# A change to a kernel

A Trainium2 kernel in raw Bass. Each change is traced through the code before it is run; then its result is given, and at the end why.

## The inputs

From the reference program:

~~~python
kernel_name = 'mk_hybrid_d1_jaxref_r4_891d67'
~~~

The reference program's inputs, by name, type and shape:

~~~text
L0_attn_a_x: float32 [8, 512, 256]
L0_attn_a_w_qkv: float32 [256, 3072]
L0_attn_a_w_out: float32 [1024, 256]
L0_attn_a_b_out: float32 [256]
L0_attn_b_w_aq: float32 [256, 8, 128]
L0_attn_b_w_ak: float32 [256, 8, 128]
L0_attn_b_w_av: float32 [256, 8, 128]
L0_attn_b_w_ao: float32 [8, 128, 256]
L0_ffn_norm_w: float32 [256]
L0_ffn_gate_w: float32 [8, 256]
L0_ffn_gate_b: float32 [8]
L0_ffn_mlp1_w: float32 [8, 512, 256]
L0_ffn_mlp1_b: float32 [8, 512]
L0_ffn_mlp2_w: float32 [8, 256, 256]
L0_ffn_mlp2_b: float32 [8, 256]
~~~

## The kernel

This version passes the check below. Parts that the changes do not touch are left out, as marked.

~~~python
from contextlib import ExitStack
import numpy as np
import concourse.bass as bass
from concourse import mybir
F32 = mybir.dt.float32
F32R = mybir.dt.float32r
I32 = mybir.dt.int32
U32 = mybir.dt.uint32
ALU = mybir.AluOpType
ACT = mybir.ActivationFunctionType
AX = mybir.AxisListType.X
NB, N, D = 8, 512, 256
TT = N // 128
NT = NB * TT
NU = NB * 8
# ... lines 16 to 36 left out
def program(nc, T):
    ctx = ExitStack()
    def sem(name):
        return ctx.enter_context(nc.semaphore(name))
    def dram(name, shape):
        return nc.dram_tensor(name, shape, F32).ap()
    with ctx:
# ... lines 44 to 85 left out
        on = sb("on", [128, NSP], F32R)
# ... lines 87 to 104 left out
        d_cst, v_mh, d_gw = sem("d_cst"), sem("v_mh"), sem("d_gw")
        d_wo = sem("d_wo")
        d_w1s, p_w1, d_w1o, d_w, d_w2 = (sem(n) for n in ("d_w1s", "p_w1", "d_w1o", "d_w", "d_w2"))
        r_ms, r_rk, r_op, r_sl, r_c = (sem(n) for n in ("r_ms", "r_rk", "r_op", "r_sl", "r_c"))
        d_sc, d_z, r_cn, r_tab, r_et, r_sel = (sem(n) for n in ("d_sc", "d_z", "r_cn", "r_tab", "r_et", "r_sel"))
        d_id, r_val, r_st, r_ls = (sem(n) for n in ("d_id", "r_val", "r_st", "r_ls"))
        d_g, f_x = [sem(f"d_g{i}") for i in range(4)], sem("f_x")
        a_whi, v_wlo = sem("a_whi"), sem("v_wlo")
        d_st = [sem(f"d_st{i}") for i in range(8)]
        d_b0, a_bh, v_bl, d_b1 = sem("d_b0"), sem("a_bh"), sem("v_bl"), sem("d_b1")
        class Phase:
            def __init__(self, s, nx):
                self.m_x, self.m_qk, self.m_v, self.m_s = (sem(n + s) for n in ("m_x", "m_qk", "m_v", "m_s"))
                self.m_t, self.m_o, self.m_y = (sem(n + s) for n in ("m_t", "m_o", "m_y"))
                self.m_h, self.m_lg = sem("m_h" + s), sem("m_lg" + s)
                self.a_xT, self.a_q, self.a_exp, self.a_pt = (sem(n + s) for n in ("a_xT", "a_q", "a_exp", "a_pt"))
                self.a_o = sem("a_o" + s)
                self.n_p = sem("n_p" + s)
                self.a_h, self.a_hT, self.a_ev = (sem(n + s) for n in ("a_h", "a_hT", "a_ev"))
                self.v_xT, self.v_mx, self.v_rc = (sem(n + s) for n in ("v_xT", "v_mx", "v_rc"))
                self.v_x1 = sem("v_x1" + s)
                self.v_st = [sem("v_st0" + s), sem("v_st1" + s)]
                self.v_xn, self.v_xl, self.v_lg = (sem(n + s) for n in ("v_xn", "v_xl", "v_lg"))
                self.v_top, self.v_w = sem("v_top" + s), sem("v_w" + s)
                self.p_rs = [sem("p_rs0" + s), sem("p_rs1" + s)]
                self.p_r2, self.p_xs = sem("p_r2" + s), sem("p_xs" + s)
                self.d_x = [sem(f"d_x{i}{s}") for i in range(nx)]
                self.d_h, self.d_r = sem("d_h" + s), sem("d_r" + s)
# ... lines 133 to 182 left out
        def route(e, q, ph, bt, piece):
# ... lines 184 to 202 left out
            else:
                e.wait_ge(r_op, 2 * s + 2)
                if s:
                    e.wait_ge(d_sc, 128 * s)
                e.tensor_copy(dI[:], dF[:]).then_inc(r_sl, 1)
        def put_ids(e, ph, bt, n):
            s = NB * ph + bt
            t, j = divmod(n, 2)
# ... lines 211 to 217 left out
            e.indirect_dma_start(slotD[ph], bass.IndirectOffsetOnAxis(ap=dI[:, t, j:j + 1], axis=0), cst[:, col:col + 1],
                                 None).then_inc(d_sc, 16)
        Gs = []
        def gather(e, ph, q, a):
            if a == 0:
                e.wait_ge(r_ls, 4 * ph + 2)
                e.wait_ge(q.d_h, 16 * K1)
                e.wait_ge(q.p_xs, NB - 2)
# ... lines 226 to 233 left out
        def fetch_ids(e, ph, k):
            e.wait_ge(d_sc, 128 * (NB * ph + (K1, NB)[k]))
# ... lines 236 to 309 left out
            elif piece == 15:
                e.wait_ge(r_tab, b + 13)
                e.tensor_tensor(dt[:], dt[:], tk[:, 0:E], ALU.subtract).then_inc(r_tab, 1)
        def pick(e, ph, k):
            n = (L1, L2)[k]
            e.wait_ge(r_sel, 2 * ph + k + 1)
            e.wait_ge(d_id, 16 * (2 * ph + k + 1))
            for h in range(2):
                i = e.matmul(bank[7][:, 64:64 + n], idT[:, h], Sel[:, h, 0:n], start=h == 0, stop=h == 1)
            i.then_inc(r_val, 1)
        def places(e, ph, k, piece):
            n, off, b = (L1, L2)[k], (0, L1)[k], 4 * (2 * ph + k)
            v, w = ls[:, 0, 0:n], ls[:, 1, 0:n]
            if piece == 0:
                e.wait_ge(r_val, 2 * ph + k + 1)
                e.tensor_copy(v, bank[7][:, 64:64 + n]).then_inc(r_st, 1)
            elif piece == 1:
                e.wait_ge(r_st, b + 1)
                e.tensor_scalar(pl[:, 0, 0:n], v, float(NT * 128), float(NT * 128), ALU.is_gt, ALU.mult).then_inc(r_st, 1)
            elif piece == 2:
                e.scalar_tensor_tensor(pl[:, 1, 0:n], v, 0.0, cst[:, C_PAD + off:C_PAD + off + n], ALU.is_equal,
                                       ALU.mult).then_inc(r_st, 1)
            elif piece == 3:
                e.tensor_scalar(w, v, -1.0, 0.0, ALU.add, ALU.max).then_inc(r_st, 1)
            elif piece == 4:
                e.wait_ge(r_st, b + 4)
                e.tensor_tensor(idx[:, off:off + n], w, pl[:, 0, 0:n], ALU.subtract).then_inc(r_ls, 1)
            else:
                e.scalar_tensor_tensor(place[:, off:off + n], v, -1.0, pl[:, 1, 0:n], ALU.add, ALU.add).then_inc(r_ls, 1)
        def attention_a():
            c = ExitStack()
            def b(name, shape, dt=F32):
                return sb(f"{name}_0", shape, dt, c)
            q = Phase("", 3)
            v_q, v_v, p_kd, p_xb, v_kz = (sem(n) for n in ("v_q", "v_v", "p_kd", "p_xb", "v_kz"))
            v_z, v_gw, v_w1 = sem("v_z"), sem("v_gw"), sem("v_w1")
            d_tab, p_qs = sem("d_tab"), sem("p_qs")
            with c:
                Wh = b("Wh", [128, 2, 3072], F32R)
                Wl = b("Wl", [128, 2, 3072], F32R)
                reach(PB + 64 * 1024, "gap_0", c)
                W1h = W1A[:].rearrange("p x k n -> p x (k n)")
                xTh = b("xTh", [128, 2, 2, 512], F32R)
                xTl = b("xTl", [128, 2, 2, 512], F32R)
                QS, KS = (b(f"q{i}", [128, 2, 2, 512], F32R) for i in range(2))
                KL = b("q2", [128, 2, 2, 512], F32R)
                V = b("V", [128, 2, TT, 512])
                P = b("P", [128, 3, WIDE])
                PT = b("PT", [128, 2, WIDE])
                OT = b("OT", [128, 8, 512])
                tab = b("tab", [128, 512])
                q.spare = nc.sbuf_base + 2 * TT * D * 4
                X = b("X", [128, 3, TT, D])
                xn = b("xn", [128, TT, D])
                mn, rs, rc = (b(n, [128, 3, 4]) for n in ("mn", "rs", "rc"))
                sts, mvs, ves, rstds, hh, ss, r2, lg, v8, i8, if8, dv = gate_buffers(b)
                hT = stage
                def turned(bt, kc):
                    return 2 * bt + kc + 1
                def score(h, t):
                    o = bank[2 + (3 * h + min(3 - t, 2)) % 2]
                    return o[:, 256:384] if t == 0 else o[:, 0:(t + 1) * 128]
                def v_bank(g, t):
                    if g == 0:
                        return t % 2
                    return 1 if g % 2 and t == 3 else 7
                def flip(h, part):
                    return 3 * h + part
                def halves(u, j):
                    return 4 * u + 2 * j + 2
                def tensor(e):
# ... lines 381 to 393 left out
                    def proj_qk(u, j):
                        bt, p = divmod(u, 8)
# ... lines 396 to 401 left out
                        if j and u > 5 and u % 8 == 6:
                            e.wait_ge(v_v, u + 2)
                        elif u == 0:
                            e.wait_ge(v_v, 3 + j)
                        else:
                            e.wait_ge(v_q, halves(u - 1, j))
# ... lines 408 to 414 left out
                    def proj_v(g, t):
                        bt, half = divmod(g, 2)
# ... lines 417 to 422 left out
                        if g == 0 and t > 1:
                            e.wait_ge(v_v, t - 1)
                        elif g and v_bank(g, t) == 1:
                            e.wait_ge(v_q, halves(4 * g + 1, 1))
                        elif g and t:
                            e.wait_ge(v_v, 4 * g + t)
                        elif g % 2:
                            if bt + 1 < NB:
                                e.wait_ge(q.v_xT, turned(bt + 1, 1))
                            else:
                                e.wait_ge(r_tab, 1)
                        elif g > 2:
                            e.wait_ge(r_op, 2 * bt - 3)
                        elif g:
                            e.wait_ge(v_v, 4 * g - 1)
                        o, ts = bank[v_bank(g, t)][:], slice(t * 128, (t + 1) * 128)
                        for kc in range(2):
                            h, l = Wh[:, kc, c0:c0 + 512], Wl[:, kc, c0:c0 + 512]
                            e.matmul(o, xTh[:, bt % 2, kc, ts], h, start=kc == 0, stop=False)
                            e.matmul(o, xTh[:, bt % 2, kc, ts], l, start=False, stop=False)
                            i = e.matmul(o, xTl[:, bt % 2, kc, ts], h, start=False, stop=kc == 1)
                        i.then_inc(q.m_v, 1)
                    def scores(h, t):
                        u, hl = divmod(h, 2)
                        k = u % 2
                        w = (t + 1) * 128
                        ts = slice(t * 128, w)
                        o = score(h, t)
                        if h == 0 and t == 3:
                            e.wait_ge(v_kz, 2)
                        if t == 3 and hl == 0:
                            e.wait_ge(q.a_q, halves(u, 1))
                            e.wait_ge(v_q, halves(u, 1))
                            e.wait_ge(p_kd, 2 * u + 2)
                        if t == 3 and h:
                            e.wait_ge(q.v_mx, 4 * h - 2)
                        elif t == 2 and h:
                            e.wait_ge(q.v_mx, 4 * h)
                        elif t == 1:
                            e.wait_ge(q.v_mx, 4 * h + 1)
                        e.matmul(o, QS[:, k, hl, ts], KS[:, k, hl, 0:w], start=True, stop=False)
                        i = e.matmul(o, QS[:, k, hl, ts], KL[:, k, hl, 0:w], start=False, stop=True)
                        if t != 1:
                            i.then_inc(q.m_s, 1)
                    def turn_p(h, part):
                        n = flip(h, part)
                        o = bank[4 + n % 2]
                        if part == 0:
                            e.wait_ge(q.n_p, h + 1)
                        if n > 1:
                            e.wait_ge(q.a_pt, n - 1)
                        at = 0
                        for cc in PARTS[part]:
                            for t in range(cc, TT):
                                i = e.transpose(o[:, at:at + 128],
                                                P[:, h % 3, OFF[t] + cc * 128:OFF[t] + cc * 128 + 128], ident)
                                at += 128
                        i.then_inc(q.m_t, 1)
                    def attend(u):
                        g = u // 4
                        e.wait_ge(q.a_pt, 6 * u + 6)
                        if u % 4 == 0:
                            e.wait_ge(v_v, 4 * g + 4)
                        if u:
                            e.wait_ge(q.a_o, u)
                        for cc in range(TT):
                            w = 512 - cc * 128
# ... lines 490 to 494 left out
                    def outproj(bt, half):
                        if half:
                            e.wait_ge(q.v_x1, 2 * bt + 1)
                        else:
# ... lines 499 to 504 left out
                            else:
                                e.wait_ge(v_v, 8 * bt + 12)
# ... lines 507 to 515 left out
                    def gate_turn(bt, kc):
                        e.wait_ge(q.a_h, bt + 1)
                        if kc == 0:
                            e.wait_ge(q.v_x1, 2 * bt + 2)
                            e.wait_ge(q.v_xT, turned(min(bt + 2, NB - 1), 1))
                            if bt < NB - 1:
                                e.wait_ge(v_v, 8 * bt + 15)
# ... lines 523 to 547 left out
                    for u in range(NU):
                        bt, p = divmod(u, 8)
                        nx = bt + 1 < NB
                        for hl in range(2):
                            h = 2 * u + hl
                            if h + 2 < 2 * NU:
# ... lines 554 to 563 left out
                            if u + 2 + hl < NU:
# ... lines 565 to 578 left out
                                e.wait_ge(q.v_lg, bt)
                                if bt == NB - 1:
                                    e.wait_ge(r_st, 1)
                                rank(e, 0, bt - 1)
                            if p == 3 and bt and hl:
                                if bt == NB - 1:
                                    e.wait_ge(r_tab, 1)
                                gate_turn(bt - 1, 0)
                            if p == 4 and bt and hl == 0:
                                gate_turn(bt - 1, 1)
                        if p == 4 and bt:
                            gate_logits(bt - 1)
                        attend(u)
                    return outproj, gate_turn, gate_logits
                def scalar(e):
                    def split(n):
                        cn, kc = SPLIT[n]
                        cs = slice(cn * 512, (cn + 1) * 512)
                        if cn < 2:
                            e.wait_ge(p_qs, (0, 1, 6, 7).index(n) + 1)
                        else:
                            e.wait_ge(d_st[n % 8], 16 * (n // 8) + 16)
                        e.copy(Wh[:, kc, cs], OT[:, n % 8]).then_inc(a_whi, 1)
                    def x_high(bt, kc):
                        e.wait_ge(q.m_x, turned(bt, kc))
                        if bt > 1 and kc == 0:
                            e.wait_ge(q.m_qk, 16 * bt - 16)
                            e.wait_ge(q.m_v, 8 * bt - 8)
                        e.copy(xTh[:, bt % 2, kc], bank[7][:]).then_inc(q.a_xT, 1)
                    def high(u, j):
                        e.wait_ge(q.m_qk, 2 * u + j + 1)
                        if u > 1:
                            e.wait_ge(q.m_s, 6 * u - 6)
                            if j:
                                e.wait_ge(p_kd, 2 * u - 2)
                        for hl in range(2):
                            own = slice(64 * hl, 64 * hl + 64)
                            e.copy((QS, KS)[j][own, u % 2, hl], bank[j][own, :]).then_inc(q.a_q, 1)
                    def exps(h):
                        pb = h % 3
                        e.wait_ge(q.v_mx, 4 * h + 4)
                        if h > 2:
                            e.wait_ge(q.v_rc, h - 2)
                        for t in range(TT):
                            ps = P[:, pb, OFF[t]:OFF[t] + (t + 1) * 128]
                            i = e.activation(ps, ps, ACT.Exp, bias=mn[:, pb, t:t + 1], scale=-1.0,
                                             accum_out=rs[:, pb, t:t + 1])
                        i.then_inc(q.a_exp, 1)
                    def copy_p(h, part):
                        n = flip(h, part)
                        cs = PARTS[part]
                        w = sum((TT - cc) * 128 for cc in cs)
                        e.wait_ge(q.m_t, n + 1)
                        if h > 1 and part == 0:
                            e.wait_ge(q.m_o, h // 2)
                        e.copy(PT[:, h % 2, PTO[cs[0]]:PTO[cs[0]] + w], bank[4 + n % 2][:, 0:w]).then_inc(q.a_pt, 1)
                    def heads(u):
                        e.wait_ge(q.m_o, u + 1)
                        if u == 0:
                            e.wait_ge(v_wlo, 12)
                        if u > 7:
                            e.wait_ge(q.m_y, 2 * (u // 8))
                        e.copy(OT[:, u % 8], bank[6][:]).then_inc(q.a_o, 1)
                    def gate_in(bt):
                        e.wait_ge(q.v_xl, 4 * bt + 4)
                        e.wait_ge(q.p_r2, 5 * bt + 5)
                        if bt:
                            e.wait_ge(q.d_h, 16 * bt)
                            e.wait_ge(q.m_h, 2 * bt)
# ... lines 648 to 676 left out
                    for u in range(NU):
                        bt, p = divmod(u, 8)
                        nx = bt + 1 < NB
                        for hl in range(2):
# ... lines 681 to 688 left out
                            if h + 2 < 2 * NU:
                                exps(h + 2)
                            if u + 2 + hl < NU:
# ... lines 692 to 700 left out
                def vector(e):
                    def split(n):
                        cn, kc = SPLIT[n]
                        cs = slice(cn * 512, (cn + 1) * 512)
# ... lines 705 to 708 left out
                        if t == 0 and w == 0:
                            e.wait_ge(q.d_x[bt % 3], 16 * (bt // 3) + 16)
                        elif t == 0:
                            e.wait_ge(q.v_x1, 2 * bt + 2)
                        e.bn_stats(sts[:, w, t], X[:, bt % 3, t]).then_inc(q.v_st[w], 1)
                    def gather_stats(w, bt):
                        e.wait_ge(q.v_st[w], 5 * bt + 4)
                        for t in range(TT):
                            i = e.bn_aggr(mvs[:, w, t], sts[:, w, t])
                        i.then_inc(q.v_st[w], 1)
                    def normal(w, bt, t):
                        if t == 0:
                            e.wait_ge(q.p_rs[w], 2 * bt + 2)
                            if w == 0 and bt > 2:
                                e.wait_ge(q.d_r, 16 * bt - 32)
                            elif w:
                                e.wait_ge(q.m_x, turned(min(bt + 1, NB - 1), 1))
                                if bt > NB - 3:
                                    e.wait_ge(q.d_r, 16 * bt)
                        e.tensor_scalar(xn[:, t], X[:, bt % 3, t], mvs[:, w, t, 0:1], rstds[:, w, t:t + 1],
                                        ALU.subtract, ALU.mult).then_inc((q.v_xn, q.v_xl)[w], 1)
                    def x_low(bt, kc):
                        e.wait_ge(q.a_xT, turned(bt, kc))
                        e.tensor_tensor(xTl[:, bt % 2, kc], bank[7][:], xTh[:, bt % 2, kc].bitcast(F32),
                                        ALU.subtract).then_inc(q.v_xT, 1)
                    def low(u, j):
                        k = u % 2
                        for hl in range(2):
                            own, other = (slice(64 * i, 64 * i + 64) for i in (hl, 1 - hl))
                            H = (QS, KS)[j][own, k, hl]
                            L = KL[own, k, hl] if j else QS[other, k, hl]
                            e.wait_ge(q.a_q, halves(u, j) - 1 + hl)
                            e.tensor_tensor(L, bank[j][own, :], H.bitcast(F32), ALU.subtract).then_inc(v_q, 1)
                    def v_copy(g, t):
                        e.wait_ge(q.m_v, 4 * g + t + 1)
                        if g > 1 and t == 0:
                            e.wait_ge(q.m_o, 4 * g - 4)
                        e.tensor_copy(V[:, g % 2, t], bank[v_bank(g, t)][:]).then_inc(v_v, 1)
                    def maxima(h, t):
                        pb, w = h % 3, (t + 1) * 128
                        e.wait_ge(q.m_s, 3 * h + min(4 - t, 3))
                        if h > 2 and t == 3:
                            e.wait_ge(q.m_t, flip(h - 3, 3))
                        if h == 0 and t == 3:
                            e.wait_ge(d_tab, 16)
                        e.tensor_tensor_reduce(out=P[:, pb, OFF[t]:OFF[t] + w], in0=score(h, t),
                                               in1=tab[:, 512 - w:512], scale=-SLOPES[h % 16], scalar=3e38, op0=ALU.add,
                                               op1=ALU.min, accum_out=mn[:, pb, t:t + 1]).then_inc(q.v_mx, 1)
                    def invert(h):
                        e.wait_ge(q.a_exp, h + 1)
                        if h > 2:
                            e.wait_ge(q.n_p, h - 2)
                        e.reciprocal(rc[:, h % 3], rs[:, h % 3]).then_inc(q.v_rc, 1)
                    def residual(bt, half):
                        k = bt % 3
                        e.wait_ge(q.m_y, 2 * bt + half + 1)
                        e.wait_ge(p_xb, 4 * bt + 4)
                        xh = X[:, k, 2 * half:2 * half + 2]
                        e.tensor_tensor(xh, bank[7][:].rearrange("p (t d) -> p t d", t=2), xh,
                                        ALU.add).then_inc(q.v_x1, 1)
                    AT_LIST = (15, 16, 17, 22, 23, 24, 25, 26, 27, 28, 33, 34, 35, 36, 37, 38)
                    def gate_norm():
                        e.wait_ge(d_gw, 48)
                        e.tensor_tensor(gw[:], gw[:], nw[:].rearrange("p (k a) -> p k a", a=1).broadcast_to([128, 2, E]),
                                        ALU.mult).then_inc(v_gw, 1)
                    def norm_w1(i):
# ... lines 775 to 777 left out
                    def between(u, s):
                        bt, p = divmod(u, 8)
# ... lines 780 to 801 left out
                            elif at in (60, 61, 62):
                                route(e, q, 0, bt - 1, at - 58)
                        if bt == NB - 1:
                            if at in AT_LIST:
                                listing(e, 0, 0, AT_LIST.index(at))
                            elif at in (55, 56, 57, 58, 59, 60):
                                places(e, 0, 0, at - 55)
                        if bt + 1 < NB:
                            if at in (0, 1, 2, 3):
                                stats(0, bt + 1, at)
                            elif at == 4:
                                gather_stats(0, bt + 1)
                            elif at in (10, 11, 12, 13):
                                normal(0, bt + 1, at - 10)
                    e.memset(mhalf[:], -0.5).then_inc(v_mh, 1)
                    e.memset(idT[:], 0.0).then_inc(v_z, 1)
                    e.memset(KL[64:128, :, 0].bitcast(F32), 0.0).then_inc(v_kz, 1)
                    e.memset(KL[0:64, :, 1].bitcast(F32), 0.0).then_inc(v_kz, 1)
                    e.wait_ge(d_cst, 32)
                    for t in range(TT):
                        stats(0, 0, t)
                    gather_stats(0, 0)
                    for t in range(TT):
                        normal(0, 0, t)
                    x_low(0, 0)
                    x_low(0, 1)
                    for n in range(6):
                        split(n)
                    for t in range(TT):
                        v_copy(0, t)
                    low(0, 0)
                    low(0, 1)
                    low(1, 0)
                    low(1, 1)
                    for h in range(2):
                        for t in (3, 2, 1, 0):
                            maxima(h, t)
                    for n in range(6, 12):
                        split(n)
                    e.wait_ge(a_bh, 1)
                    e.tensor_tensor(bl[:], stage[:, 0, 0:48], bh[:].bitcast(F32), ALU.subtract).then_inc(v_bl, 1)
                    e.memset(ones[:], 1.0)
                    e.memset(Sz[:], 0.0)
                    e.memset(tk[:], 0.0)
                    invert(0)
                    gate_norm()
                    for u in range(NU):
                        bt, p = divmod(u, 8)
                        nx = bt + 1 < NB
                        for hl in range(2):
                            h = 2 * u + hl
                            n = h + 2
                            if n < 2 * NU:
                                for t in (3, 2, 1, 0):
                                    maxima(n, t)
                                    if t == 3:
                                        invert(h + 1)
                                    between(u, 4 * hl + 3 - t)
                            elif hl == 0:
                                invert(h + 1)
                            if u + 2 < NU:
                                low(u + 2, hl)
                            if u % 4 > 1 and u // 4 + 1 < 16:
                                v_copy(u // 4 + 1, 2 * (u % 4 - 2) + hl)
                            if p == 1 and nx:
                                x_low(bt + 1, hl)
                            if p == 0 and bt:
                                residual(bt - 1, hl)
                        if bt == 0:
                            norm_w1(p)
                        between(u, 8)
                        between(u, 9)
                    return residual, stats, gather_stats, normal, (lg, v8, i8, if8, dv)
                def gpsimd(e):
                    def deviation(w, bt):
                        e.wait_ge(q.v_st[w], 5 * bt + 5)
                        e.tensor_scalar(ves[:, w], mvs[:, w, :, 1], 1e-5, None, ALU.add).then_inc(q.p_rs[w], 1)
                        e.wait_ge(q.p_rs[w], 2 * bt + 1)
                        e.tensor_tensor(rstds[:, w], ves[:, w], mhalf[:], ALU.pow).then_inc(q.p_rs[w], 1)
                    def add_bias(bt, t):
                        if t == 0:
                            e.wait_ge(q.v_xn, 4 * bt + 4)
                        e.tensor_tensor(X[:, bt % 3, t], X[:, bt % 3, t], bout[:], ALU.add).then_inc(p_xb, 1)
                    def scale_q(n):
                        e.wait_ge(d_st[n], 16)
                        e.tensor_tensor(OT[:, n], OT[:, n], PT[:, n // 6, 0:512], ALU.mult).then_inc(p_qs, 1)
                    def split_w1(i):
                        k = W1_ORDER[i]
                        raw, H = stage[:].rearrange("p a b -> p (a b)"), W1h[:, k % W1_STAY]
                        e.wait_ge(v_w1, 2 * i + 2)
                        e.tensor_copy(H, raw).then_inc(p_w1, 1)
                        e.wait_ge(p_w1, 2 * i + 1)
                        e.tensor_tensor(raw.bitcast(F32R), raw, H.bitcast(F32), ALU.subtract).then_inc(p_w1, 1)
                    def copy_k(u):
                        bt, p = divmod(u - 2, 8)
                        if u == 0:
                            e.wait_ge(p_xb, 4)
                            e.wait_ge(p_qs, 4)
                        elif p == 1 and bt + 1 < NB:
                            e.wait_ge(q.p_rs[0], 2 * bt + 4)
                        elif p == 2 and bt > 0:
                            e.wait_ge(q.p_r2, 5 * bt)
                        elif p == 4 and bt > 0:
# ... lines 905 to 914 stand in the diff
                            e.wait_ge(q.m_s, 6 * u - 6)
                        for hl in range(2):
                            own, other = (slice(64 * i, 64 * i + 64) for i in (hl, 1 - hl))
                            if u or hl:
                                e.wait_ge(p_kd, 2 * u + hl)
                            if u > 1 and hl == 0:
                                e.wait_ge(q.n_p, 2 * u - 2)
                            e.wait_ge(q.a_q, 4 * u + 3 + hl)
                            e.tensor_copy(KS[other, u % 2, hl], KS[own, u % 2, hl].bitcast(F32)).then_inc(p_kd, 1)
                    def scale(h):
                        e.wait_ge(q.v_rc, h + 1)
                        e.wait_ge(p_kd, 2 * min((h + 4) // 2, NU))
                        for t in range(TT):
                            w = (t + 1) * 128
                            ps = P[:, h % 3, OFF[t]:OFF[t] + w]
                            i = e.tensor_tensor(ps, ps, rc[:, h % 3, t:t + 1].broadcast_to([128, w]), ALU.mult)
                        i.then_inc(q.n_p, 1)
                    def mean_square(bt):
                        e.wait_ge(q.p_rs[1], 2 * bt + 2)
                        e.tensor_tensor(ss[:], mvs[:, 1, :, 1], rstds[:, 1], ALU.mult).then_inc(q.p_r2, 1)
                        e.wait_ge(q.p_r2, 5 * bt + 1)
                        e.tensor_tensor(ss[:], ss[:], rstds[:, 1], ALU.mult).then_inc(q.p_r2, 1)
                        e.wait_ge(q.p_r2, 5 * bt + 2)
                        e.tensor_scalar(ss[:], ss[:], EPS, None, ALU.add).then_inc(q.p_r2, 1)
                        if bt:
                            e.wait_ge(q.a_h, bt)
                        e.wait_ge(q.p_r2, 5 * bt + 3)
                        e.tensor_tensor(r2[:], ss[:], mhalf[:], ALU.pow).then_inc(q.p_r2, 2)
                    def residual(bt):
                        e.wait_ge(q.a_h, bt + 1)
                        e.tensor_tensor(xn[:], X[:, bt % 3], xn[:], ALU.add).then_inc(q.p_xs, 1)
                    for i in range(16):
                        e.memset(PT[:, i // 8, 64 * (i % 8):64 * (i % 8) + 64], 0.125 / SLOPES[i])
                    e.wait_ge(d_cst, 32)
                    e.wait_ge(v_mh, 1)
                    deviation(0, 0)
                    scale_q(0)
                    scale_q(1)
                    scale_q(6)
                    scale_q(7)
                    for t in range(TT):
                        add_bias(0, t)
                    copy_k(0)
                    copy_k(1)
                    scale(0)
                    for u in range(NU):
                        bt, p = divmod(u, 8)
                        scale(2 * u + 1)
                        if u + 2 < NU:
                            copy_k(u + 2)
                        if u == NU - 1:
                            for a in range(4):
                                gather(e, 0, q, a)
                        else:
                            scale(2 * u + 2)
                        if p == 3 and bt:
                            residual(bt - 1)
                        if p == 1 and bt:
                            deviation(1, bt - 1)
                            mean_square(bt - 1)
                        if p == 0 and bt + 1 < NB:
                            deviation(0, bt + 1)
                        if 1 < p < 6 and bt + 1 < NB:
                            add_bias(bt + 1, p - 2)
                        if bt == 0:
                            split_w1(u)
                        if p == 7 and bt and bt + 1 < NB:
                            for n in range(4):
                                put_ids(e, 0, bt - 1, n)
                        if p == 0 and bt > 1:
                            for n in range(4, 8):
                                put_ids(e, 0, bt - 2, n)
                    return deviation, mean_square, residual
                def sync(e):
                    def store(bt):
                        e.wait_ge(q.a_h, bt + 1)
                        e.dma_start(hDv[0][bt], hh[:]).then_inc(q.d_h, 16)
                        e.wait_ge(q.p_xs, bt + 1)
                        e.dma_start(rDv[0][bt], xn[:]).then_inc(q.d_r, 16)
                    e.dma_start(cst[:], T["c_cst"]).then_inc(d_cst, 16)
                    e.dma_start(bout[:], T["b_out"].partition_broadcast(128)).then_inc(d_cst, 16)
                    e.dma_start(X[:, 0], T["x"][0].rearrange("(t p) d -> p t d", p=128)).then_inc(q.d_x[0], 16)
                    for n in range(12):
# ... lines 998 to 1016 left out
                    for bt in range(NB):
# ... lines 1018 to 1021 left out
                        for n in (1, 2) if bt == 0 else (bt + 2,) if bt + 2 < NB else ():
                            if bt:
                                e.wait_ge(q.p_xs, bt)
                            e.dma_start(X[:, n % 3], T["x"][n].rearrange("(t p) d -> p t d", p=128)).then_inc(q.d_x[n % 3], 16)
                        if bt == 0:
                            e.wait_ge(d_b1, 32)
                            for i, k in enumerate(W1_ORDER):
# ... lines 1029 to 1031 left out
                                e.wait_ge(p_w1, 2 * i + 2)
                                e.dma_start(w1hD[:, k], W1h[:, k % W1_STAY].bitcast(F32)).then_inc(d_w1o, 16)
                                e.dma_start(w1lD[:, k], stage[:].rearrange("p a b -> p (a b)")).then_inc(d_w1o, 16)
                    e.wait_ge(q.m_qk, 2 * NU)
# ... lines 1036 to 1038 left out
        def attention_b(experts_finals, q_a):
# ... lines 1040 to 1043 left out
            a_v, v_rp, p_rf, p_lo = sem("a_v"), sem("v_rp"), sem("p_rf"), sem("p_lo")
            d_tab, d_yg, v_cb = sem("d_tabb"), sem("d_yg"), sem("v_cb")
            a_yw, p_cb = sem("a_yw"), sem("p_cb")
            q.p_lo = p_lo
            with c:
# ... lines 1049 to 1076 left out
                def tensor(e):
# ... lines 1078 to 1091 left out
                    def proj_qk(u, j):
                        bt, p = divmod(u, 8)
# ... lines 1094 to 1108 left out
                    def proj_v(g, t):
                        bt, half = divmod(g, 2)
# ... lines 1111 to 1120 left out
                        o, ts = bank[t % 2][:], slice(t * 128, (t + 1) * 128)
# ... lines 1122 to 1133 left out
                    def scores(u, t):
                        k = u % 2
                        w = (t + 1) * 128
                        ts = slice(t * 128, w)
                        o = score(u, t)
                        if t == 3:
                            e.wait_ge(q.a_q, 2 * u + 2)
# ... lines 1141 to 1150 left out
                        if t != 1:
                            i.then_inc(q.m_s, 1)
                    def turn_p(u, part):
                        n = 3 * u + part
                        o = bank[4 + n % 2]
                        if part == 0:
                            e.wait_ge(q.n_p, u + 1)
# ... lines 1158 to 1219 left out
                    for u in range(NU):
                        bt, p = divmod(u, 8)
                        nx = bt + 1 < NB
                        if u + 1 < NU:
# ... lines 1224 to 1247 left out
                        if u + 3 < NU:
# ... lines 1249 to 1267 left out
                def scalar(e):
# ... lines 1269 to 1274 left out
                    def high(u):
                        for j, H in enumerate((Qh, Kh)):
                            e.wait_ge(p_rf, 2 * u + j + 1)
                            if u > 1 and j == 0:
                                e.wait_ge(q.m_s, 3 * u - 3)
                            e.copy(H[:, u % 2], rf[:, j]).then_inc(q.a_q, 1)
# ... lines 1281 to 1297 left out
                    def scale(u):
# ... lines 1299 to 1302 left out
                        i.then_inc(q.n_p, 1)
# ... lines 1304 to 1316 left out
                    def gate_in(bt):
                        e.wait_ge(q.v_xl, 4 * bt + 4)
                        e.wait_ge(q.p_r2, 5 * bt + 5)
# ... lines 1320 to 1350 left out
                    for u in range(NU):
                        bt, p = divmod(u, 8)
# ... lines 1353 to 1358 left out
                        if u and u + 2 < NU:
                            high(u + 2)
                        v = u + 3 < NU and (u + 3) % 4 == 0
                        if v:
                            v_copy((u + 3) // 4, 0)
                        if u + 1 < NU:
# ... lines 1365 to 1367 left out
                        if u + 1 < NU:
# ... lines 1369 to 1374 left out
                        if u + 1 < NU:
# ... lines 1376 to 1390 left out
                def vector(e):
                    def combine(bt, n):
                        t, j = divmod(n, 2)
# ... lines 1394 to 1415 left out
                    def normal(w, bt, t):
                        if t == 0:
                            e.wait_ge(q.p_rs[w], 2 * bt + 2)
# ... lines 1419 to 1438 left out
                    def maxima(u, t):
                        pb, w = u % 2, (t + 1) * 128
                        e.wait_ge(q.m_s, 3 * u + min(4 - t, 3))
# ... lines 1442 to 1446 left out
                    def invert(u):
                        e.wait_ge(q.a_exp, u + 1)
                        if u > 1:
                            e.wait_ge(q.n_p, u - 1)
# ... lines 1451 to 1457 left out
                    def between(u, s):
                        bt, p = divmod(u, 8)
# ... lines 1460 to 1517 left out
                    for u in range(NU):
                        bt, p = divmod(u, 8)
                        nx = bt + 1 < NB
                        if u + 1 < NU:
# ... lines 1522 to 1533 left out
                        if u + 1 < NU and (v or u + 3 >= NU):
                            invert(u + 1)
                        if u + 3 < NU:
# ... lines 1537 to 1547 left out
                def gpsimd(e):
                    def deviation(w, bt):
                        e.wait_ge(q.v_st[w], 5 * bt + 5)
                        e.tensor_scalar(ves[:, w], mvs[:, w, :, 1], 1e-5, None, ALU.add).then_inc(q.p_rs[w], 1)
                        e.wait_ge(q.p_rs[w], 2 * bt + 1)
                        e.tensor_tensor(rstds[:, w], ves[:, w], mhalf[:], ALU.pow).then_inc(q.p_rs[w], 1)
                    def mean_square(bt):
                        e.wait_ge(q.p_rs[1], 2 * bt + 2)
                        e.tensor_tensor(ss[:], mvs[:, 1, :, 1], rstds[:, 1], ALU.mult).then_inc(q.p_r2, 1)
                        e.wait_ge(q.p_r2, 5 * bt + 1)
                        e.tensor_tensor(ss[:], ss[:], rstds[:, 1], ALU.mult).then_inc(q.p_r2, 1)
                        e.wait_ge(q.p_r2, 5 * bt + 2)
                        e.tensor_scalar(ss[:], ss[:], EPS, None, ALU.add).then_inc(q.p_r2, 1)
                        if bt:
                            e.wait_ge(q.a_h, bt)
                        e.wait_ge(q.p_r2, 5 * bt + 3)
                        e.tensor_tensor(r2[:], ss[:], mhalf[:], ALU.pow).then_inc(q.p_r2, 2)
                    def residual(bt):
                        e.wait_ge(q.a_h, bt + 1)
                        e.tensor_tensor(xl[:], X[:, bt % 3], xl[:], ALU.add).then_inc(q.p_xs, 1)
# ... lines 1568 to 1576 left out
                    def rope(u, j):
                        e.wait_ge(v_rp, 2 * u + j + 1)
                        if u:
                            e.wait_ge(q.a_q, 2 * (u - 1) + j + 1)
                            e.wait_ge(p_lo, 2 * (u - 1) + j + 1)
                        e.tensor_tensor(rf[:, j], rp[:, j, 0], rp[:, j, 1], ALU.add).then_inc(p_rf, 1)
                    def low(u):
                        for j, (H, L) in enumerate(((Qh, Ql), (Kh, Kl))):
                            e.wait_ge(q.a_q, 2 * u + j + 1)
                            if u > 1 and j == 0:
                                e.wait_ge(q.m_s, 3 * u - 3)
# ... lines 1588 to 1596 left out
                    for u in range(NU):
                        bt, p = divmod(u, 8)
                        if u and u + 2 < NU:
# ... lines 1600 to 1613 left out
                        if u + 3 < NU:
# ... lines 1615 to 1618 left out
                        if u == NU - 1:
# ... lines 1620 to 1635 left out
                def fetch_x(e, bt):
                    if bt > 2:
                        e.wait_ge(q.p_xs, bt - 2)
                    e.dma_start(X[:, bt % 3], rDv[0][bt]).then_inc(q.d_x[bt % 3], 16)
                def sync(e):
                    def store(bt):
                        e.wait_ge(q.a_h, bt + 1)
                        e.dma_start(hDv[1][bt], hh[:]).then_inc(q.d_h, 16)
                        e.wait_ge(q.p_xs, bt + 1)
                        e.dma_start(rDv[1][bt], xl[:]).then_inc(q.d_r, 16)
                    e.wait_ge(q_a.m_y, 2 * NB)
                    e.wait_ge(q_a.p_xs, NB)
# ... lines 1648 to 1665 left out
        d_br, v_bz = sem("d_br"), sem("v_bz")
        d_y = [sem(f"d_y{i}") for i in range(2)]
        a_fx, v_fx, f_up, v_gl, a_sg, v_ac = (
            sem(n) for n in ("a_fx", "v_fx", "f_up", "v_gl", "a_sg", "v_ac"))
        f_a, a_at, f_dn, a_y = (sem(n) for n in ("f_a", "a_at", "f_dn", "a_y"))
        d_end, a_fin, v_fin, d_xr = (sem(n) for n in ("d_end", "a_fin", "v_fin", "d_xr"))
        def experts(ph, q):
# ... lines 1673 to 1678 left out
            with c:
# ... lines 1680 to 1709 left out
                def scores_over(e):
                    e.wait_ge(q.m_s, (6, 3)[ph] * NU)
                    e.wait_ge(q.v_mx, (8, 4)[ph] * NU)
                    e.wait_ge(q.m_x, 2 * NB)
                def tensor(e, late):
                    outproj, gate_turn, gate_logits = late
                    def flip_x(a):
                        o = bank[2]
                        e.wait_ge(d_g[a % 4], 16 * (ph * ((NS + 3 - a % 4) // 4) + a // 4 + 1))
                        if a == 0:
                            e.wait_ge(q.v_mx, (8, 4)[ph] * NU)
# ... lines 1721 to 1725 left out
                    def up(a):
                        k, o = a % 2, bank[a % 2]
                        if a == 0:
                            e.wait_ge(r_et, 2 * ph + 1)
                            e.wait_ge(p_w1, 2 * E)
# ... lines 1731 to 1755 left out
                    def down(a):
                        k, o = a % 2, bank[4 + a % 2][:, 0:D]
                        if a == 0:
                            e.wait_ge(d_w2, 16 * ph + 16)
                            e.wait_ge(q.a_pt, (6, 3)[ph] * NU)
# ... lines 1761 to 1799 left out
                def scalar(e, late):
# ... lines 1801 to 1825 left out
                    def split(n):
                        cn, kc = SPLIT[n]
                        cs = slice(cn * 512, (cn + 1) * 512)
                        if n == 0:
                            e.wait_ge(q.m_o, NU)
# ... lines 1831 to 1864 left out
                def vector(e, late):
# ... lines 1866 to 1884 left out
                    def split(n):
                        cn, kc = SPLIT[n]
                        cs = slice(cn * 512, (cn + 1) * 512)
# ... lines 1888 to 1971 left out
                def sync(e, store):
# ... lines 1973 to 1978 left out
                    else:
                        e.wait_ge(q.m_qk, 2 * NU)
                        e.dma_start(flat(W1l[:]), w1lD).then_inc(d_w, 16)
                        e.dma_start(W2[:], T["w2"]).then_inc(d_w2, 16)
                        e.wait_ge(q.a_q, 2 * NU)
                        e.wait_ge(q.p_lo, 2 * NU)
# ... lines 1985 to 2006 left out
                    if last:
                        e.wait_ge(q.p_xs, NB)
# ... lines 2009 to 2081 left out
    seen = (c[None, :] - 384) <= p[:, None]
# ... lines 2083 to 2131 left out
~~~

## The check

Each version is built for the chip and then run in the instruction-level simulator with its race detector on. The run must end, and the outputs must be finite and agree with the reference within bounds. A version can fail by a data race, a semaphore race, a deadlock, NaN or inf, wrong values, a read of memory that it has not written, or a refusal by the build. The simulator fills memory that was never written with NaN and refuses most reads of bytes that still belong to an earlier tile.

## Change 1, to the kernel above

~~~diff
--- before.py
+++ after.py
@@ -905,10 +905,6 @@
                             e.wait_ge(q.p_xs, bt)
                         if 2 < p < 7 and bt + 1 < NB:
                             e.wait_ge(p_xb, 4 * bt + 2 + p)
-                        if p == 0 and bt > 1:
-                            e.wait_ge(d_sc, 128 * bt - 192)
-                        elif p == 1 and bt > 1:
-                            e.wait_ge(d_sc, 128 * bt - 128)
                         if 2 < u < 11:
                             e.wait_ge(p_w1, 2 * (u - 2))
                         if u > 1:
~~~

### Trace

1. The diff has one hunk, in `copy_k(u)` on the GpSimd stream of `attention_a`, where `bt, p = divmod(u - 2, 8)`.
 - It deletes `e.wait_ge(d_sc, 128 * bt - 192)` for `p == 0 and bt > 1`.
 - It deletes `e.wait_ge(d_sc, 128 * bt - 128)` for `p == 1 and bt > 1`.
 - It touches only semaphore `d_sc`. No buffer, bank, shape or index changes. The effects behind the waits are the scatters of `put_ids`: destination `slotD[0]`, offsets `dI[:, t, j:j + 1]`, source a `cst` column.

2. What the waits observed. In loop trip u, `copy_k(u + 2)` sees the loop's own bt and p.
 - Trip 15 (bt 1, p 7) issues `put_ids(e, 0, 0, 0..3)`, each +16, total 64.
 - Trip 16 (bt 2, p 0): `copy_k(18)` waited for 64. Later in that trip `put_ids(e, 0, 0, 4..7)` brings the total to 128.
 - Trip 17: `copy_k(19)` waited for 128.
 - Middle, bt 4: trip 31 issues s = 2, n 0..3, reaching 320. Trip 32 waited for 320 and issues n 4..7, reaching 384. Trip 33 waited for 384.
 - Last, bt 7: trip 55 issues s = 5, n 0..3, reaching 704. Trip 56 waited for 704 and issues n 4..7, reaching 768. Trip 57 waited for 768.
 Every deleted wait was satisfiable and only held the Pool stream until its own DMAs finished. No increment was deleted, so no remaining wait loses its supply.

3. Does `copy_k` itself need the scatters finished? Its remaining body is `e.tensor_copy(KS[other, u % 2, hl], KS[own, u % 2, hl].bitcast(F32))`, guarded by `m_s`, `p_kd`, `n_p` and `a_q`, besides waits on other semaphores in its opening branches. The scatters read `dI` and `cst` and write DRAM `slotD`. `KS` is none of these. The copy's own read and its overwrite keep their waits: `e.wait_ge(q.a_q, 4 * u + 3 + hl)` and `e.wait_ge(q.m_s, 6 * u - 6)`. That closes it.

4. Can `dI` be overwritten while a scatter still reads its offsets? The printed writer is the vector line `e.tensor_copy(dI[:], dF[:]).then_inc(r_sl, 1)`, and just before it stands `if s: e.wait_ge(d_sc, 128 * s)`. For s = 1 that asks for 128, all eight scatters of s = 0. For s = 5 it asks for 640, all forty of s = 0..4. The protection sits on the writing engine itself and does not borrow the Pool wait. Closed by that line.

5. Can `wait_ge(d_sc, 128 * s)` be met by a mixture of increments? The Trainium skill's DMA page warns that two DMAs in flight on one semaphore can fill an intermediate count together. At 128·s every scatter of steps below s must have contributed. Early contributions from step s would be the danger. The offsets for s are made only by the `dI` copy after that same wait, signalled on `r_sl`. The lines of `put_ids` that consume `r_sl` are left out, but the diff does not alter them. With that handshake, later scatters start only after the threshold, and 128·s is the full sum of everything issued. The intermediate values 64, 192, ..., 704 lose their printed Pool waiters, which removes partial-count waits rather than adding one.

6. Is the later reader of `slotD` still covered? `fetch_ids` begins with `e.wait_ge(d_sc, 128 * (NB * ph + (K1, NB)[k]))`, a whole multiple of 128. The scatters of step K1 follow the vector wait for 128·K1 through `dI`, so the fetch waits for full completion itself. Closed by that line.

7. Do the two halves of one step now overlap in `slotD`? Yes: in trip 16, n 4..7 may start while n 0..3 are in flight. The skill says DMAs are not ordered by their queue, so this is real new concurrency. Within each half, four scatters were already issued in succession with no printed wait between them. Each takes different slot offsets; the routing arithmetic that makes them distinct is left out. `cst` is only read. Printed lines show no same-address conflict.

8. Did `p_kd` or `n_p` carry scatter completion to another engine? `scale` waits on `p_kd`, TensorE waits on `n_p` and `p_kd` for P and KS, ScalarE on `p_kd` for KS, and VectorE on `n_p` for `rc`. The printed users of scatter results, in steps 4 and 6, name `d_sc` directly. At most eight scatters are outstanding, since step s + 1 needs 128·(s + 1). The descriptor ring limit cannot be totalled from the printed lines.

9. Fewer waits cannot add a dependency cycle, and no value computation changes. The riskiest new access is the second group of `slotD` scatters beside the first. Reuse of `dI` is closed by `e.wait_ge(d_sc, 128 * s)` in `route`, and reading `slotD` by the first line of `fetch_ids`. The forecast is a pass, with residual doubt in the omitted `put_ids` and `route` lines.

Verdict before the run: it passes the check (chance of passing: 77 in 100).

### Result

The version failed with a data race.

~~~text
RaceCondition: Serialization hazard (Pool instruction with Q7 core 4 reading SBUF partitions 64-79 then Pool instruction with Q7 core 0 reading SBUF partitions 64-79): the earlier instruction completes at semaphore $114 >= 64 and engine Pool has only waited for $114 >= 0 when the current instruction issues; two Q7 cores both reading, or both writing, the same 16 SBUF partitions at the same time can corrupt data and hang the Pool engine (seen on trn2 hardware). Make the Pool engine wait for the earlier instruction's completion before it issues the current one.
Earlier instruction:
I-33803 :  PL DMACopy out=[dt.float32@slotD0_set:[[1, 32768], [1, 1]]] in=[dt.float32@cst_set+260:[[466, 128], [1, 1]], dt.int32@dI_set+3:[[8, 128], [1, 1]], R[Pool_last_index_33801]] queue=qPoolDynamic mode=Copy oob_is_err=True cce_op=AluOpType.bypass single_packet=False ant_dge_precooked=False  update:S[d_sc]+=16
Current instruction:
I-33817 :  PL TensorCopy wait:S[a_q]>=76 out=[dt.float32r@q1_0_set+512:[[2048, 64], [1, 512]]] in=[dt.float32@q1_0_set+131584:[[2048, 64], [1, 512]]]  update:S[p_kd]++1
~~~

## Why change 1 failed

Another version passed the same check. Against the failing version (the hunks that bear on the fault; 4 others are left out):

~~~diff
--- before.py
+++ after.py
@@ -739,6 +739,13 @@
                             L = KL[own, k, hl] if j else QS[other, k, hl]
                             e.wait_ge(q.a_q, halves(u, j) - 1 + hl)
                             e.tensor_tensor(L, bank[j][own, :], H.bitcast(F32), ALU.subtract).then_inc(v_q, 1)
+                    def copy_k(u):
+                        if u > 1:
+                            e.wait_ge(q.m_s, 6 * u - 6)
+                        for hl in range(2):
+                            own, other = (slice(64 * i, 64 * i + 64) for i in (hl, 1 - hl))
+                            e.wait_ge(q.a_q, 4 * u + 3 + hl)
+                            e.tensor_copy(KS[other, u % 2, hl], KS[own, u % 2, hl].bitcast(F32)).then_inc(v_kd, 1)
                     def v_copy(g, t):
                         e.wait_ge(q.m_v, 4 * g + t + 1)
                         if g > 1 and t == 0:
@@ -867,6 +876,8 @@
                                 x_low(bt + 1, hl)
                             if p == 0 and bt:
                                 residual(bt - 1, hl)
+                        if u + 2 < NU:
+                            copy_k(u + 2)
                         if bt == 0:
                             norm_w1(p)
                         between(u, 8)
@@ -892,34 +903,8 @@
                         e.tensor_copy(H, raw).then_inc(p_w1, 1)
                         e.wait_ge(p_w1, 2 * i + 1)
                         e.tensor_tensor(raw.bitcast(F32R), raw, H.bitcast(F32), ALU.subtract).then_inc(p_w1, 1)
-                    def copy_k(u):
-                        bt, p = divmod(u - 2, 8)
-                        if u == 0:
-                            e.wait_ge(p_xb, 4)
-                            e.wait_ge(p_qs, 4)
-                        elif p == 1 and bt + 1 < NB:
-                            e.wait_ge(q.p_rs[0], 2 * bt + 4)
-                        elif p == 2 and bt > 0:
-                            e.wait_ge(q.p_r2, 5 * bt)
-                        elif p == 4 and bt > 0:
-                            e.wait_ge(q.p_xs, bt)
-                        if 2 < p < 7 and bt + 1 < NB:
-                            e.wait_ge(p_xb, 4 * bt + 2 + p)
-                        if 2 < u < 11:
-                            e.wait_ge(p_w1, 2 * (u - 2))
-                        if u > 1:
-                            e.wait_ge(q.m_s, 6 * u - 6)
-                        for hl in range(2):
-                            own, other = (slice(64 * i, 64 * i + 64) for i in (hl, 1 - hl))
-                            if u or hl:
-                                e.wait_ge(p_kd, 2 * u + hl)
-                            if u > 1 and hl == 0:
-                                e.wait_ge(q.n_p, 2 * u - 2)
-                            e.wait_ge(q.a_q, 4 * u + 3 + hl)
-                            e.tensor_copy(KS[other, u % 2, hl], KS[own, u % 2, hl].bitcast(F32)).then_inc(p_kd, 1)
                     def scale(h):
                         e.wait_ge(q.v_rc, h + 1)
-                        e.wait_ge(p_kd, 2 * min((h + 4) // 2, NU))
                         for t in range(TT):
                             w = (t + 1) * 128
                             ps = P[:, h % 3, OFF[t]:OFF[t] + w]
@@ -950,14 +935,10 @@
                     scale_q(7)
                     for t in range(TT):
                         add_bias(0, t)
-                    copy_k(0)
-                    copy_k(1)
                     scale(0)
                     for u in range(NU):
                         bt, p = divmod(u, 8)
                         scale(2 * u + 1)
-                        if u + 2 < NU:
-                            copy_k(u + 2)
                         if u == NU - 1:
                             for a in range(4):
                                 gather(e, 0, q, a)
~~~

The message names the pair. `dI_set+3` and threshold 64 identify the step 0, n = 3 scatter of `put_ids`, the fourth +16 on `d_sc`, issued in trip 15. `S[a_q]>=76` is `4 * u + 3 + hl` with u = 18, hl = 1, issued in trip 16 by `copy_k(18)`. Its input offset is 131584 = 64·2048 + 512, so `own` starts at partition 64.

Q7 cores are counted from the operand's start partition, so core 0 reads partitions 64-79 there. The scatter reads its operands over all 128 partitions, with core 4 on 64-79. For u = 18 the deleted line waited for 128·2 − 192 = 64, exactly the completion value named. The remaining waits name no `d_sc`, hence "only waited for $114 >= 0".

The deciding rule, that two cores must not both read or both write the same 16 partitions at once, comes from the message. The GPSIMD skill page adds that consecutive Pool instructions are no barrier between cores.

The repair moves `copy_k` to VectorE with `v_kd` and removes the shifted copies from Pool. That removes this hazard rather than hiding it, although the printed hunks do not bring back the deleted `d_sc` waits. The hazard is real on trn2: a chip could corrupt data or hang. Actual harm on a chip was not run.

The trace in hindsight. Step 3 went wrong: "`KS` is none of these ... That closes it." It tested only shared bytes and assumed that Pool instructions on different tensors need no order. It never asked which Q7 core serves which partitions, though `own` is `slice(64, 128)` for hl = 1 while the scatters read `dI` and `cst` from partition 0.

The printed code pointed there. Before its copies, `copy_k` waits on Pool's own `p_xb`, `p_qs`, `p_rs`, `p_r2`, `p_xs`, `p_w1`, `p_kd` and `n_p`. Several have no data link to `KS`; the deleted `d_sc` pair belonged to that set.

Step 2's arithmetic was right, including 64 for `copy_k(18)`, but "only held the Pool stream" described the protection as if it were idle. Step 9 inherited the error and ranked the second scatter group riskiest.

Step 7's overlap of scatter halves is not the reported fault. Only the `p == 0` wait (64 in trip 16) stood between the two halves of a step; the `p == 1` wait came after both had been issued. The printed hunks of the passing version restore neither, and it passed; that settles nothing for a chip.

To carry over. When a Pool self-wait is removed before a compute instruction whose operand starts at a nonzero partition, compare Q7 core-to-partition maps with the earlier Pool instructions still in flight, software-generated DMAs included, even if no tensor is shared.
